# A change to a kernel

A Trainium2 kernel in Tile for eight cores. Each change is traced through the code before it is run; then its result is given, and at the end why.

## The inputs

From the reference program:

~~~python
kernel_name = 'mk_adj_preln_d2_adj_512_86c548'
def setup_float32(seed: int = 0):
    np.random.seed(seed)
    _w = jnp.asarray
    def _rec_inputs():
        import jax
        import jax.numpy as jnp
        _gk = jax.random.key(0)
        x = -0.0003929 + 0.9999 * jax.random.normal(jax.random.fold_in(_gk, 1), (32, 512, 512), jnp.float32)
        _w = (1.0 + jnp.arange(512, dtype=jnp.float32)) ** -0.5
        _w = _w / _w.mean()
        _pij = jnp.clip(0.0078125 * _w[:, None] * _w[None, :], 0.0, 1.0)
        _a = jax.random.uniform(jax.random.fold_in(_gk, 2), (512, 512)) < _pij
        _a = jnp.logical_or(_a, jnp.eye(512, dtype=bool))
        _af = _a.astype(jnp.float32)
        _af = _af * jax.random.uniform(jax.random.fold_in(_gk, 3), (512, 512), jnp.float32, 0.05, 1)
        adj = _af
        return x, adj
    x, adj = _rec_inputs()
    def _L0_gnn_setup():
        import jax, jax.numpy as jnp
        import numpy as np
        B, N, D, O = (8, 4096, 512, 512)
        key = jax.random.key(0)
        k1, k2, k3, k4 = jax.random.split(key, 4)
        x = jax.random.normal(k1, (B, N, D), dtype=jnp.float32)
        adj = jax.random.uniform(k2, (N, N), dtype=jnp.float32)
        weight = jax.random.normal(k3, (D, O), dtype=jnp.float32) * 0.02
        bias = jax.random.normal(k4, (O,), dtype=jnp.float32) * 0.02
        return {'x': x, 'adj': adj, 'weight': weight, 'bias': bias}
    _L0_gnn_all = _L0_gnn_setup()
    _L0_gnn_in = {k: v for k, v in _L0_gnn_all.items() if k in ('weight', 'bias', )}
    del _L0_gnn_all
    def _L1_gnn_setup():
        import jax, jax.numpy as jnp
        import numpy as np
        B, N, D, H = (4, 2048, 512, 8)
        HD = D // H
        key = jax.random.key(0)
        ks = jax.random.split(key, 10)
        x = jax.random.normal(ks[0], (B, N, D), dtype=jnp.float32)
        adj = (jax.random.uniform(ks[1], (N, N)) < 0.1).astype(jnp.float32)
        s = 1.0 / np.sqrt(D)
        Wq = jax.random.normal(ks[2], (D, D), dtype=jnp.float32) * s
        Wk = jax.random.normal(ks[3], (D, D), dtype=jnp.float32) * s
        Wv = jax.random.normal(ks[4], (D, D), dtype=jnp.float32) * s
        Wo = jax.random.normal(ks[5], (D, D), dtype=jnp.float32) * s
        bq = jnp.zeros((D,), jnp.float32)
        bk = jnp.zeros((D,), jnp.float32)
        bv = jnp.zeros((D,), jnp.float32)
        bo = jnp.zeros((D,), jnp.float32)
        return {'x': x, 'adj': adj, 'Wq': Wq, 'bq': bq, 'Wk': Wk, 'bk': bk, 'Wv': Wv, 'bv': bv, 'Wo': Wo, 'bo': bo}
    _L1_gnn_all = _L1_gnn_setup()
    _L1_gnn_in = {k: v for k, v in _L1_gnn_all.items() if k in ('Wq', 'bq', 'Wk', 'bk', 'Wv', 'bv', 'Wo', 'bo', )}
    del _L1_gnn_all
    return {
        "x": x,
        "adj": adj,
        "L0_gnn_weight": _L0_gnn_in["weight"],
        "L0_gnn_bias": _L0_gnn_in["bias"],
        "L1_gnn_Wq": _L1_gnn_in["Wq"],
        "L1_gnn_bq": _L1_gnn_in["bq"],
        "L1_gnn_Wk": _L1_gnn_in["Wk"],
        "L1_gnn_bk": _L1_gnn_in["bk"],
        "L1_gnn_Wv": _L1_gnn_in["Wv"],
        "L1_gnn_bv": _L1_gnn_in["bv"],
        "L1_gnn_Wo": _L1_gnn_in["Wo"],
        "L1_gnn_bo": _L1_gnn_in["bo"],
    }
def setup_inputs():
    return {k: jnp.asarray(v).astype(jnp.bfloat16) for k, v in setup_float32(0).items()}
~~~

## The kernel

This version passes the check below.

~~~python
from concourse import mybir
from concourse.masks import make_identity
from concourse.libnrt import PhysicalAddress, get_dma_mask_from_physical, logical_to_physical_core_id
FP32 = mybir.dt.float32
BF16 = mybir.dt.bfloat16
ACT = mybir.ActivationFunctionType
ALU = mybir.AluOpType
AX = mybir.AxisListType
P = 128
T = 4
N = 512
H = 8
HD = 64
NB = 4
EPS = 1e-5
def input_shard_spec():
    return {"x": (("core_a", "core_b", "hbm"), None, None)}
def kernel(tc, ins, outs):
    from contextlib import ExitStack
    nc = tc.nc
    x, adj, out = ins["x"], ins["adj"], outs[0]
    with ExitStack() as stack:
        pool = lambda name, bufs, **k: stack.enter_context(tc.tile_pool(name=name, bufs=bufs, **k))
        const = pool("const", 1)
        one = pool("one", 1)
        work = pool("work", 2)
        small = pool("small", 3)
        ppool = pool("pp", 12)
        xpool = pool("xx", 3)
        psS = stack.enter_context(tc.psum_pool(name="psS", bufs=2))
        psM = stack.enter_context(tc.psum_pool(name="psM", bufs=3))
        psO = stack.enter_context(tc.psum_pool(name="psO", bufs=1))
        xs = [const.tile([P, T, N], BF16, name=f"xt{b}") for b in range(NB)]
        x_v = [x[b, :, :].rearrange("(t p) d -> p t d", p=P) for b in range(NB)]
        adj_n = const.tile([P, T, N], BF16, name="adj_n")
        adj_v = adj[:, :].rearrange("(t p) m -> p t m", p=P)
        W = {}
        def load_w(k, eng):
            w = const.tile([P, T, N], BF16, name="w_" + k)
            eng.dma_start(out=w[:], in_=ins[k][:, :].rearrange("(t p) o -> p t o", p=P))
            W[k] = w
        x_tile = lambda t, eng: eng.dma_start(out=xs[0][:, t, :], in_=x_v[0][:, t, :])
        x_tile(0, nc.sync)
        x_tile(2, nc.scalar)
        x_tile(1, nc.sync)
        x_tile(3, nc.scalar)
        nc.sync.dma_start(out=adj_n[:, 0:2, :], in_=adj_v[:, 0:2, :])
        nc.scalar.dma_start(out=adj_n[:, 2:4, :], in_=adj_v[:, 2:4, :])
        b0 = const.tile([P, N], BF16, name="b0")
        load_w("L0_gnn_weight", nc.sync)
        nc.scalar.dma_start(out=b0[:], in_=ins["L0_gnn_bias"][:].partition_broadcast(P))
        load_w("L1_gnn_Wq", nc.sync)
        load_w("L1_gnn_Wk", nc.sync)
        load_w("L1_gnn_Wv", nc.sync)
        nc.sync.dma_start(out=xs[1][:], in_=x_v[1])
        load_w("L1_gnn_Wo", nc.sync)
        bo = const.tile([P, N], BF16, name="bo")
        nc.sync.dma_start(out=bo[:], in_=ins["L1_gnn_bo"][:].partition_broadcast(P))
        nc.sync.dma_start(out=xs[2][:], in_=x_v[2])
        nc.sync.dma_start(out=xs[3][:], in_=x_v[3])
        pid = nc.sync.partition_id()
        ident = const.tile([P, P], BF16, name="ident")
        make_identity(nc, ident[:])
        halves = const.tile([P, T], FP32, name="halves")
        nc.gpsimd.memset(halves[:], -0.5)
        bcol = const.tile([P, 3, T], BF16, name="bcol")
        for i, k in enumerate(("L1_gnn_bq", "L1_gnn_bk", "L1_gnn_bv")):
            nc.gpsimd.dma_start(out=bcol[:, i, :], in_=ins[k][:].rearrange("(t p) -> p t", p=P))
        bcf = const.tile([P, 3, T], FP32, name="bcf")
        zeros = const.tile([P, N], BF16, name="zeros")
        nc.vector.memset(zeros[:], 0.0)
        ones = const.tile([1, P], BF16, name="ones")
        nc.vector.memset(ones[:], 1.0)
        now = [0.0]
        pend = []
        seq = [0]
        def at(dt, fn):
            seq[0] += 1
            pend.append((now[0] + dt, seq[0], fn))
        def adv(dt):
            end = now[0] + dt
            while True:
                due = [e for e in pend if e[0] <= end]
                if not due:
                    break
                e = min(due, key=lambda e: e[:2])
                pend.remove(e)
                now[0] = max(now[0], e[0])
                e[2]()
            now[0] = end
        done = set()
        def need(*keys):
            for k in keys:
                while k not in done:
                    adv(0.1)
        def flush():
            while pend:
                adv(1.0)
        adjT = const.tile([P, T, N], BF16, name="adjT")
        ET = const.tile([P, T, N], BF16, name="ET")
        bo2 = const.tile([P, N], FP32, name="bo2")
        vaug = []
        for i in range(2):
            v = const.tile([P, T, H, HD + 1], BF16, name=f"vaug{i}")
            nc.gpsimd.memset(v[:, :, :, HD : HD + 1], 1.0)
            vaug.append(v)
        def transpose4(dst, src, evac):
            ps = psM.tile([P, T, P], BF16, name="mm")
            for c in range(T):
                nc.tensor.transpose(ps[:, c, :], src[:, c * P : (c + 1) * P], ident[:])
            adv(0.3)
            evac(dst, ps[:])
        def group(lhs, rhs, evac, i):
            ps = psM.tile([P, N], FP32, name="mm")
            for c in range(T):
                nc.tensor.matmul(ps[:], lhs(c, i), rhs(c), start=c == 0, stop=c == T - 1)
            adv(1.06)
            evac(i, ps)
        e_n = one.tile([P, T, N], BF16, name="e_n")
        m_n = xpool.tile([P, T, N], FP32, name="x2")
        nmxs = {}
        def mask_rows(t):
            amax = small.tile([P, 1], FP32, name="amax")
            nc.vector.tensor_reduce(out=amax[:], in_=adj_n[:, t, :], axis=AX.X, op=ALU.max)
            nc.vector.tensor_scalar(m_n[:, t, :], adj_n[:, t, :], -1.0, 1e9, ALU.add, ALU.mult)
            nmxs[t] = small.tile([P, 1], FP32, name="nmx", bufs=4)
            nc.vector.tensor_scalar(nmxs[t][:], amax[:], -1.0, -1e9, ALU.add, ALU.mult)
        def mask_exp(t):
            nc.scalar.activation(e_n[:, t, :], m_n[:, t, :], ACT.Exp, bias=nmxs[t][:])
        def mask_T(t):
            transpose4(ET[:, :, t * P : (t + 1) * P], e_n[:, t, :], nc.vector.tensor_copy)
        def make_bo2():
            bvb = const.tile([P, T, P], BF16, name="bvb")
            nc.vector.tensor_copy(bvb[:], bcol[:, 2, :].unsqueeze(2).to_broadcast([P, T, P]))
            group(
                lambda c, i: bvb[:, c, :],
                lambda c: W["L1_gnn_Wo"][:, c, :],
                lambda i, ps: nc.vector.tensor_tensor(bo2[:], ps[:], bo[:], ALU.add),
                0,
            )
        def ln_tile(src):
            st = small.tile([P, 6], FP32, name="st", bufs=8)
            mv = small.tile([P, 2], FP32, name="mv", bufs=8)
            nc.vector.bn_stats(st[:], src)
            nc.vector.bn_aggr(mv[:], st[:])
            ve = small.tile([P, 1], FP32, name="ve", bufs=8)
            nc.vector.tensor_scalar(ve[:], mv[:, 1:2], EPS, None, ALU.add)
            rs = small.tile([P, 1], FP32, name="rs", bufs=8)
            nc.gpsimd.tensor_tensor(rs[:], ve[:], halves[:, 0:1], ALU.pow)
            return mv, rs
        hs, xbs, yTs, hns, hTs, qs, ks, ys, oTs = ({} for _ in range(9))
        def tile_of(d, b, name, pool=None):
            if b not in d:
                d[b] = (pool or one).tile([P, T, N], BF16, name=name)
            return d[b]
        def ln1(b, t):
            xt = xs[b]
            h = tile_of(hs, b, "h", work)
            mv, rs = ln_tile(xt[:, t, :])
            nm = small.tile([P, 1], FP32, name="nm", bufs=8)
            def mid():
                nc.vector.scalar_tensor_tensor(nm[:], mv[:, 0:1], -1.0, rs[:], ALU.mult, ALU.mult)
            def fin():
                nc.scalar.activation(h[:, t, :], xt[:, t, :], ACT.Relu, scale=rs[:], bias=nm[:])
                done.add(("h", b, t))
            at(2.0, mid)
            at(3.4, fin)
        def add_b0(b, t):
            if t == 0:
                xbs[b] = xpool.tile([P, T, N], FP32, name="x2")
            nc.gpsimd.tensor_tensor(xbs[b][:, t, :], xs[b][:, t, :], b0[:], ALU.add)
        def add_bo2(b, t):
            nc.gpsimd.tensor_tensor(xbs[b][:, t, :], xbs[b][:, t, :], bo2[:], ALU.add)
        def yT_(b, i):
            yT = tile_of(yTs, b, "yT")
            need(*(("h", b, t) for t in range(T)))
            h = hs[b]
            group(lambda c, i: h[:, c, i * P : (i + 1) * P], lambda c: adjT[:, c, :], lambda i, ps: nc.scalar.copy(yT[:, i, :], ps[:]), i)
        def L0_(b, i):
            hn = tile_of(hns, b, "hn")
            xb, yT = xbs[b], yTs[b]
            def evac(i, ps):
                nc.vector.tensor_tensor(xb[:, i, :], ps[:], xb[:, i, :], ALU.add)
                mv, rs = ln_tile(xb[:, i, :])
                def fin():
                    nc.vector.tensor_scalar(hn[:, i, :], xb[:, i, :], mv[:, 0:1], rs[:], ALU.subtract, ALU.mult)
                    done.add(("hn", b, i))
                at(2.4, fin)
            group(lambda c, i: yT[:, c, i * P : (i + 1) * P], lambda c: W["L0_gnn_weight"][:, c, :], evac, i)
        def hT_(b, t):
            need(("hn", b, t))
            hT = tile_of(hTs, b, "hT")
            transpose4(hT[:, :, t * P : (t + 1) * P], hns[b][:, t, :], lambda d, s: nc.scalar.activation(d, s, ACT.Relu))
        def qk_(b, i, j, on_dve):
            z = tile_of((qs, ks)[j], b, "qT" if j == 0 else "kT", work)
            w = W["L1_gnn_Wq" if j == 0 else "L1_gnn_Wk"]
            hT = hTs[b]
            def evac(i, ps):
                if on_dve:
                    nc.vector.tensor_scalar(z[:, i, :], ps[:], bcf[:, j, i : i + 1], None, ALU.add)
                else:
                    nc.scalar.activation(z[:, i, :], ps[:], ACT.Identity, bias=bcf[:, j, i : i + 1])
            group(lambda c, i: w[:, c, i * P : (i + 1) * P], lambda c: hT[:, c, :], evac, i)
        def q_(b, i):
            qk_(b, i, 0, False)
        def k_(b, i):
            qk_(b, i, 1, False)
        def v_(b, i):
            v, hT = vaug[b % 2], hTs[b]
            group(
                lambda c, i: hT[:, c, i * P : (i + 1) * P],
                lambda c: W["L1_gnn_Wv"][:, c, :],
                lambda i, ps: nc.vector.tensor_copy(v[:, i, :, 0:HD], ps[:].rearrange("p (h d) -> p h d", h=H)),
                i,
            )
        def scores(b, s):
            hp, kt2 = s // 2, s % 2
            qT, kT = qs[b], ks[b]
            tiles = []
            for kt in (2 * kt2, 2 * kt2 + 1):
                ps = psS.tile([P, 2, N], FP32, name="S")
                for i in range(2):
                    sl = slice(i * HD, (i + 1) * HD)
                    nc.tensor.matmul(ps[:, i, :], kT[sl, hp, kt * P : (kt + 1) * P], qT[sl, hp, :], start=True, stop=True, tile_position=(i * HD, 0))
                tiles.append((kt, ps))
            adv(0.65)
            for n, (kt, ps) in enumerate(tiles):
                pe = work.tile([P, 2, N], BF16, name="pe", bufs=3)
                nc.scalar.activation(pe[:], ps[:], ACT.Exp, scale=0.125)
                pt = ppool.tile([P, 2, N], BF16, name="pt")
                pts.setdefault((b, hp), []).append(pt)
                def mult(pe=pe, pt=pt, kt=kt):
                    nc.vector.tensor_tensor(pt[:], pe[:], ET[:, kt, :].unsqueeze(1).to_broadcast([P, 2, N]), ALU.mult)
                    done.add(("p", b, hp, kt))
                at(1.2 + 0.95 * n, mult)
        def av(b, hd):
            need(*(("p", b, hd // 2, kt) for kt in range(T)))
            v, on, pt = vaug[b % 2], ons[b], pts[b, hd // 2]
            po = psO.tile([P, T, HD + 1], FP32, name="O")
            for qt in range(T):
                for kt in range(T):
                    nc.tensor.matmul(po[:, qt, :], pt[kt][:, hd % 2, qt * P : (qt + 1) * P], v[:, kt, hd, :], start=kt == 0, stop=kt == T - 1)
            adv(0.7)
            ri = small.tile([P, T, 1], FP32, name="ri")
            nc.vector.reciprocal(ri[:], po[:, :, HD : HD + 1])
            nc.vector.tensor_tensor(on[:, :, hd, :], po[:, :, 0:HD], ri[:].to_broadcast([P, T, HD]), ALU.mult)
        def av_half(b, hp, qh):
            need(*(("p", b, hp, kt, qh) for kt in range(T)))
            v, on, pt = vaug[b % 2], ons[b], pts[b, hp, qh]
            po = psO.tile([P, 2, 2, HD + 1], FP32, name="O")
            for i in range(2):
                for j in range(2):
                    for kt in range(T):
                        nc.tensor.matmul(
                            po[:, i, j, :], pt[kt // 2][:, i, kt % 2, j * P : (j + 1) * P], v[:, kt, 2 * hp + i, :], start=kt == 0, stop=kt == T - 1
                        )
            adv(0.7)
            ri = small.tile([P, 2, 2, 1], FP32, name="ri")
            nc.vector.reciprocal(ri[:], po[:, :, :, HD : HD + 1])
            nc.vector.tensor_tensor(
                on[:, 2 * qh : 2 * qh + 2, 2 * hp : 2 * hp + 2, :].rearrange("p q h d -> p h q d"),
                po[:, :, :, 0:HD],
                ri[:].to_broadcast([P, 2, 2, HD]),
                ALU.mult,
            )
        def scores_half(b, hp, qh):
            qT, kT = qs[b], ks[b]
            sets = []
            Q = N // 2
            for kt2 in range(2):
                ps = psS.tile([P, 2, 2, Q], FP32, name="S")
                for j in range(2):
                    kt = 2 * kt2 + j
                    for i in range(2):
                        sl = slice(i * HD, (i + 1) * HD)
                        nc.tensor.matmul(ps[:, i, j, :], kT[sl, hp, kt * P : (kt + 1) * P], qT[sl, hp, qh * Q : (qh + 1) * Q], start=True, stop=True, tile_position=(i * HD, 0))
                sets.append((kt2, ps))
            adv(0.65)
            for n, (kt2, ps) in enumerate(sets):
                pe = work.tile([P, 2, 2, Q], BF16, name="pe", bufs=3)
                nc.scalar.activation(pe[:], ps[:], ACT.Exp, scale=0.125)
                pt = ppool.tile([P, 2, 2, Q], BF16, name="pt")
                pts.setdefault((b, hp, qh), []).append(pt)
                def mult(pe=pe, pt=pt, kt2=kt2):
                    nc.vector.tensor_tensor(
                        pt[:], pe[:], ET[:, 2 * kt2 : 2 * kt2 + 2, qh * Q : (qh + 1) * Q].unsqueeze(1).to_broadcast([P, 2, 2, Q]), ALU.mult
                    )
                    for kt in (2 * kt2, 2 * kt2 + 1):
                        done.add(("p", b, hp, kt, qh))
                at(1.2 + 0.95 * n, mult)
        def oT_(b, t):
            oT = tile_of(oTs, b, "oT")
            transpose4(oT[:, :, t * P : (t + 1) * P], ons[b][:, t, :, :].rearrange("p h d -> p (h d)"), nc.scalar.copy)
        def Wo_(b, i):
            y = tile_of(ys, b, "y", work)
            oT, xb = oTs[b], xbs[b]
            group(
                lambda c, i: oT[:, c, i * P : (i + 1) * P],
                lambda c: W["L1_gnn_Wo"][:, c, :],
                lambda i, ps: nc.vector.tensor_tensor(y[:, i, :], ps[:], xb[:, i, :], ALU.add),
                i,
            )
        pieces = [(b, t, t + 2) for b in range(NB - 1) for t in (0, 2)] + [(NB - 1, t, t + 1) for t in range(T)]
        every = {(b, t0): nc.dram_tensor(f"every{b}_{t0}", [8, t1 - t0, P, N], BF16) for b, t0, t1 in pieces}
        phys_of = [[logical_to_physical_core_id(r, k, trn_type="TRN2") for r in range(128)] for k in range(2)]
        def send(b, t0, t1):
            y = ys[b]
            dst = every[b, t0]
            sem = cc.sems[pieces.index((b, t0, t1))]
            for arm in tc.SwitchCoreId([E.Pool], n=256):
                rank = arm.logical % 8
                target = phys_of[arm.node_id_4 & 1][arm.logical - rank]
                mask = get_dma_mask_from_physical(arm.pa.phys, target)
                if rank:
                    pa = PhysicalAddress.from_phys(target)
                    cc.remote_dma(
                        dst[rank, :, :, :].rearrange("t p d -> p t d"),
                        y[:, t0:t1, :],
                        remote_sem=sem,
                        pid=pa.pnc,
                        routing_id=pa.rid,
                        dma_engine_mask=mask,
                    )
                else:
                    cc.wait_entry_barrier(synchronizes=[])
                    total = 0
                    for k in range(1, 8):
                        total += bin(get_dma_mask_from_physical(phys_of[arm.node_id_4 & 1][arm.logical + k], target)).count("1")
                    cc.wait_inc(sem, total, acquire=[dst[:, :, :, :]])
            outv = out[:, :, :].rearrange("(r b) (t p) d -> b r t p d", b=NB, p=P)[b]
            nc.sync.dma_start(out=outv[0, t0:t1, :, :].rearrange("t p d -> p t d"), in_=y[:, t0:t1, :], cond=pid == 0)
            return dst, outv
        def store(b, t0, t1, sent):
            dst, outv = sent
            n = t1 - t0
            nc.sync.dma_start(
                out=outv[1:8, t0:t1, :, :].rearrange("r t p d -> r (t p d)"),
                in_=dst[1:8, :, :, :].rearrange("r t p d -> r (t p d)"),
                cond=pid == 0,
            )
        E = mybir.EngineType
        ons, pts = {}, {}
        n_ = lambda f, *idx: [(f, 1, i) for i in idx]
        b_ = lambda f, *idx: [(f, 0, i) for i in idx]
        p_ = lambda f, *idx: [(f, -1, i) for i in idx]
        cc = stack.enter_context(
            tc.collective(replica_groups=[list(range(8))], shared_outs=[e[:, :, :, :] for e in every.values()], sems=len(pieces))
        )
        def ship(b, t0, t1):
            sent = send(b, t0, t1)
            store(b, t0, t1, sent)
        def S_(b, i):
            scores(b, i)
        def av_(b, hd):
            av(b, hd)
        def ln1_(b, i):
            ln1(b, i)
        def x0_(b, i):
            add_b0(b, i)
        def x2_(b, i):
            add_bo2(b, i)
        def ship_(b, i):
            at(0.8, lambda: ship(b, i, i + 2))
        def bo2_(b, i):
            if b == 0:
                make_bo2()
        def window(b, plan):
            for f, d, i in plan:
                if 0 <= b + d < NB:
                    f(b + d, i)
        PLAN = (
            p_(av_, 6) + b_(v_, 0) + b_(S_, 0) + n_(x0_, 0) + b_(v_, 1, 2) + p_(av_, 7) + b_(v_, 3)
            + b_(S_, 1) + b_(bo2_, 0) + n_(x0_, 1) + b_(q_, 1) + p_(oT_, 0, 1) + b_(x2_, 0, 1) + b_(k_, 1) + p_(oT_, 2, 3)
            + b_(S_, 2) + n_(x0_, 2) + b_(av_, 0) + p_(Wo_, 0, 1) + p_(ship_, 0) + b_(q_, 2) + b_(x2_, 2, 3)
            + b_(S_, 3) + n_(x0_, 3) + b_(av_, 1) + b_(k_, 2) + n_(yT_, 0, 1)
            + b_(S_, 4) + [(ln1_, 2, 0)] + b_(av_, 2) + n_(yT_, 2, 3) + b_(q_, 3)
            + b_(S_, 5) + [(ln1_, 2, 1)] + b_(av_, 3) + b_(k_, 3) + n_(L0_, 0, 1)
            + b_(S_, 6) + [(ln1_, 2, 2)] + b_(av_, 4) + n_(L0_, 2, 3)
            + b_(S_, 7) + [(ln1_, 2, 3)] + b_(av_, 5) + n_(hT_, 0, 1) + p_(Wo_, 2) + n_(hT_, 2, 3) + p_(Wo_, 3) + p_(ship_, 2)
            + n_(q_, 0) + n_(k_, 0)
        )
        FIRST = [(ln1_, 1, i) for i in range(T)]
        def hS(b, i):
            scores_half(b, i % T, i // T)
        def avA(b, hp):
            av_half(b, hp, 0)
        def avB(b, hp):
            av_half(b, hp, 1)
        def tail_(b, i):
            at(0.8, lambda: ship(b, i, i + 1))
        LAST = (
            p_(av_, 6) + b_(v_, 0) + b_(hS, 0) + b_(x2_, 0, 1) + b_(q_, 1) + p_(av_, 7) + b_(k_, 1)
            + b_(v_, 1) + b_(hS, 1) + b_(x2_, 2, 3) + b_(v_, 2) + p_(oT_, 0, 1) + b_(v_, 3) + p_(oT_, 2, 3) + p_(Wo_, 0)
            + b_(avA, 0) + p_(Wo_, 1) + p_(ship_, 0) + b_(q_, 2) + b_(k_, 2)
            + p_(Wo_, 2) + b_(hS, 2) + b_(avA, 1) + p_(Wo_, 3) + p_(ship_, 2) + b_(q_, 3) + b_(k_, 3)
            + b_(hS, 3) + b_(avA, 2) + b_(hS, 4) + b_(avA, 3) + b_(hS, 5) + b_(oT_, 0, 1) + b_(avB, 0)
            + b_(Wo_, 0) + b_(tail_, 0) + b_(hS, 6) + b_(Wo_, 1) + b_(tail_, 1) + b_(avB, 1)
            + b_(hS, 7) + b_(avB, 2, 3) + b_(oT_, 2, 3)
            + b_(Wo_, 2) + b_(tail_, 2) + b_(Wo_, 3) + b_(tail_, 3)
        )
        def dummy(n):
            ps = psM.tile([P, N], FP32, name="mm")
            for _ in range(n):
                nc.tensor.matmul(ps[:], zeros[:, 0:P], zeros[:], start=True, stop=True)
        def startup():
            h = tile_of(hs, 0, "h", work)
            yT = tile_of(yTs, 0, "yT")
            hn = tile_of(hns, 0, "hn")
            x2 = xbs[0] = xpool.tile([P, T, N], FP32, name="x2")
            def chain(src, relu):
                st = [small.tile([P, 6], FP32, name="st", bufs=8) for _ in range(T)]
                mv = [small.tile([P, 2], FP32, name="mv", bufs=8) for _ in range(T)]
                ve = [small.tile([P, 1], FP32, name="ve", bufs=8) for _ in range(T)]
                rs = [small.tile([P, 1], FP32, name="rs", bufs=8) for _ in range(T)]
                nm = [small.tile([P, 1], FP32, name="nm", bufs=8) for _ in range(T)]
                for t in range(T + 2):
                    if t < T:
                        nc.vector.bn_stats(st[t][:], src(t))
                        nc.vector.bn_aggr(mv[t][:], st[t][:])
                        nc.vector.tensor_scalar(ve[t][:], mv[t][:, 1:2], EPS, None, ALU.add)
                        nc.gpsimd.tensor_tensor(rs[t][:], ve[t][:], halves[:, 0:1], ALU.pow)
                    u = t - 1
                    if 0 <= u < T:
                        nc.vector.scalar_tensor_tensor(nm[u][:], mv[u][:, 0:1], -1.0, rs[u][:], ALU.mult, ALU.mult)
                        relu(u, rs[u][:], nm[u][:])
            dummy(12)
            for t in range(T):
                ps = psM.tile([P, T, P], BF16, name="mm")
                for c in range(T):
                    nc.tensor.transpose(ps[:, c, :], adj_n[:, t, c * P : (c + 1) * P], ident[:])
                if t < 2:
                    nc.scalar.copy(adjT[:, :, t * P : (t + 1) * P], ps[:])
                else:
                    at(0, lambda t=t, ps=ps: nc.vector.tensor_copy(adjT[:, :, t * P : (t + 1) * P], ps[:]))
            chain(
                lambda t: xs[0][:, t, :],
                lambda t, rs, nm: nc.scalar.activation(h[:, t, :], xs[0][:, t, :], ACT.Relu, scale=rs, bias=nm),
            )
            adv(0)
            for t in range(T):
                mask_rows(t)
            pss = [psS.tile([P, 2, N], FP32, name="S") for _ in range(2)]
            for c in range(T):
                for i in range(T):
                    nc.tensor.matmul(pss[i // 2][:, i % 2, :], h[:, c, i * P : (i + 1) * P], adjT[:, c, :], start=c == 0, stop=c == T - 1)
            for i in range(T):
                (nc.vector.tensor_copy if i % 2 else nc.scalar.copy)(yT[:, i, :], pss[i // 2][:, i % 2, :])
            for t in range(T):
                mask_exp(t)
            l0 = [psM.tile([P, N], FP32, name="mm") for _ in range(2)]
            l0s = psS.tile([P, 2, N], FP32, name="S")
            l0 = [l0[0][:], l0[1][:], l0s[:, 0, :], l0s[:, 1, :]]
            for i in range(T):
                nc.tensor.matmul(l0[i], ident[:], xs[0][:, i, :], start=True, stop=False)
                nc.tensor.matmul(l0[i], ones[:], b0[0:1, :], start=False, stop=False)
                for c in range(T):
                    nc.tensor.matmul(l0[i], yT[:, c, i * P : (i + 1) * P], W["L0_gnn_weight"][:, c, :], start=False, stop=c == T - 1)
            chain(
                lambda t: l0[t],
                lambda t, rs, nm: nc.scalar.activation(hn[:, t, :], l0[t], ACT.Relu, scale=rs, bias=nm),
            )
            for t in range(T):
                done.add(("hn", 0, t))
            nc.vector.tensor_copy(bcf[:], bcol[:])
            for t in range(T):
                mask_T(t)
                nc.vector.tensor_copy(x2[:, t, :], l0[t])
                hT_(0, t)
            q_(0, 0)
            k_(0, 0)
        with tc.manual_schedule(engines={E.PE, E.DVE, E.Activation, E.Pool}):
            startup()
            for b in range(NB):
                ons[b] = work.tile([P, T, H, HD], BF16, name="on")
                if b == 0:
                    plan = list(PLAN)
                    marks = [k for k, e in enumerate(plan) if e[0] is S_][:T]
                    for t, k in reversed(list(enumerate(marks))):
                        plan.insert(k + 1, FIRST[t])
                    window(b, plan)
                else:
                    window(b, PLAN if b < NB - 1 else LAST)
            flush()
~~~

## The check

Each version is built for the chip and then run in the instruction-level simulator with its race detector on. The run must end, and the outputs must be finite and agree with the reference within bounds. A version can fail by a data race, a semaphore race, a deadlock, NaN or inf, wrong values, a read of memory that it has not written, or a refusal by the build. The simulator fills memory that was never written with NaN and refuses most reads of bytes that still belong to an earlier tile. Tile gives a tile its slot at its first write; tiles of one tag take their slots in the order in which the code first writes them, while other ready work may be reordered; a deadlock over slots is found when the kernel is built. The race detector takes semaphore waits and drains, with what follows from them, as order. Queue order serves between TensorE's matmuls and transposes, except in the row-tile case below; on another engine it does not order a compute instruction's write after an earlier compute instruction's read, whatever the distance. It also counts as data races, when nothing orders them, two engines on one PSUM bank and 32-partition quadrant, reads included; two matmuls from different row tiles of one tiling mode into one bank and quadrant; and two Pool instructions in which different Q7 cores both read or both write the same 16 partitions, the cores being counted from each operand's start partition. A wait on an engine's compute instruction covers its earlier compute instructions. Most reads of SBUF or PSUM bytes last written under another tensor's name are refused, padding included.

## Change 1, to the kernel above

~~~diff
--- before.py
+++ after.py
@@ -129,24 +129,25 @@
             nc.scalar.activation(e_n[:, t, :], m_n[:, t, :], ACT.Exp, bias=nmxs[t][:])
         def mask_T(t):
             transpose4(ET[:, :, t * P : (t + 1) * P], e_n[:, t, :], nc.vector.tensor_copy)
+        bvb = const.tile([P, T, P], BF16, name="bvb")
         def make_bo2():
-            bvb = const.tile([P, T, P], BF16, name="bvb")
-            nc.vector.tensor_copy(bvb[:], bcol[:, 2, :].unsqueeze(2).to_broadcast([P, T, P]))
             group(
                 lambda c, i: bvb[:, c, :],
                 lambda c: W["L1_gnn_Wo"][:, c, :],
                 lambda i, ps: nc.vector.tensor_tensor(bo2[:], ps[:], bo[:], ALU.add),
                 0,
             )
-        def ln_tile(src):
-            st = small.tile([P, 6], FP32, name="st", bufs=8)
-            mv = small.tile([P, 2], FP32, name="mv", bufs=8)
-            nc.vector.bn_stats(st[:], src)
-            nc.vector.bn_aggr(mv[:], st[:])
-            ve = small.tile([P, 1], FP32, name="ve", bufs=8)
-            nc.vector.tensor_scalar(ve[:], mv[:, 1:2], EPS, None, ALU.add)
-            rs = small.tile([P, 1], FP32, name="rs", bufs=8)
-            nc.gpsimd.tensor_tensor(rs[:], ve[:], halves[:, 0:1], ALU.pow)
+        def ln_pair(srcs):
+            st = small.tile([P, 2, 6], FP32, name="st2", bufs=4)
+            mv = small.tile([P, 2, 2], FP32, name="mv2", bufs=4)
+            ve = small.tile([P, 2], FP32, name="ve2", bufs=4)
+            rs = small.tile([P, 2], FP32, name="rs2", bufs=4)
+            for j in range(2):
+                nc.vector.bn_stats(st[:, j, :], srcs[j])
+            for j in range(2):
+                nc.vector.bn_aggr(mv[:, j, :], st[:, j, :])
+            nc.vector.tensor_scalar(ve[:], mv[:, :, 1], EPS, None, ALU.add)
+            nc.gpsimd.tensor_tensor(rs[:], ve[:], halves[:, 0:2], ALU.pow)
             return mv, rs
         hs, xbs, yTs, hns, hTs, qs, ks, ys, oTs = ({} for _ in range(9))
         def tile_of(d, b, name, pool=None):
@@ -156,15 +157,16 @@
         def ln1(b, t):
             xt = xs[b]
             h = tile_of(hs, b, "h", work)
-            mv, rs = ln_tile(xt[:, t, :])
-            nm = small.tile([P, 1], FP32, name="nm", bufs=8)
+            mv, rs = ln_pair([xt[:, t + j, :] for j in range(2)])
+            nm = small.tile([P, 2], FP32, name="nm2", bufs=4)
             def mid():
-                nc.vector.scalar_tensor_tensor(nm[:], mv[:, 0:1], -1.0, rs[:], ALU.mult, ALU.mult)
-            def fin():
-                nc.scalar.activation(h[:, t, :], xt[:, t, :], ACT.Relu, scale=rs[:], bias=nm[:])
-                done.add(("h", b, t))
-            at(2.0, mid)
-            at(3.4, fin)
+                nc.vector.scalar_tensor_tensor(nm[:], mv[:, :, 0], -1.0, rs[:], ALU.mult, ALU.mult)
+            def fin(j):
+                nc.scalar.activation(h[:, t + j, :], xt[:, t + j, :], ACT.Relu, scale=rs[:, j : j + 1], bias=nm[:, j : j + 1])
+                done.add(("h", b, t + j))
+            at(3.0, mid)
+            at(4.5, lambda: fin(0))
+            at(6.0, lambda: fin(1))
         def add_b0(b, t):
             if t == 0:
                 xbs[b] = xpool.tile([P, T, N], FP32, name="x2")
@@ -181,11 +183,14 @@
             xb, yT = xbs[b], yTs[b]
             def evac(i, ps):
                 nc.vector.tensor_tensor(xb[:, i, :], ps[:], xb[:, i, :], ALU.add)
-                mv, rs = ln_tile(xb[:, i, :])
-                def fin():
-                    nc.vector.tensor_scalar(hn[:, i, :], xb[:, i, :], mv[:, 0:1], rs[:], ALU.subtract, ALU.mult)
-                    done.add(("hn", b, i))
-                at(2.4, fin)
+                if i % 2 == 0:
+                    return
+                mv, rs = ln_pair([xb[:, i - 1, :], xb[:, i, :]])
+                def fin(j):
+                    nc.vector.tensor_scalar(hn[:, i - 1 + j, :], xb[:, i - 1 + j, :], mv[:, j, 0:1], rs[:, j : j + 1], ALU.subtract, ALU.mult)
+                    done.add(("hn", b, i - 1 + j))
+                at(2.6, lambda: fin(0))
+                at(2.7, lambda: fin(1))
             group(lambda c, i: yT[:, c, i * P : (i + 1) * P], lambda c: W["L0_gnn_weight"][:, c, :], evac, i)
         def hT_(b, t):
             need(("hn", b, t))
@@ -370,16 +375,15 @@
                     f(b + d, i)
         PLAN = (
             p_(av_, 6) + b_(v_, 0) + b_(S_, 0) + n_(x0_, 0) + b_(v_, 1, 2) + p_(av_, 7) + b_(v_, 3)
-            + b_(S_, 1) + b_(bo2_, 0) + n_(x0_, 1) + b_(q_, 1) + p_(oT_, 0, 1) + b_(x2_, 0, 1) + b_(k_, 1) + p_(oT_, 2, 3)
+            + b_(S_, 1) + [(ln1_, 2, 0)] + n_(x0_, 1) + b_(q_, 1) + b_(k_, 1) + p_(oT_, 0, 1) + b_(bo2_, 0) + b_(x2_, 0, 1) + p_(oT_, 2, 3)
             + b_(S_, 2) + n_(x0_, 2) + b_(av_, 0) + p_(Wo_, 0, 1) + p_(ship_, 0) + b_(q_, 2) + b_(x2_, 2, 3)
-            + b_(S_, 3) + n_(x0_, 3) + b_(av_, 1) + b_(k_, 2) + n_(yT_, 0, 1)
-            + b_(S_, 4) + [(ln1_, 2, 0)] + b_(av_, 2) + n_(yT_, 2, 3) + b_(q_, 3)
-            + b_(S_, 5) + [(ln1_, 2, 1)] + b_(av_, 3) + b_(k_, 3) + n_(L0_, 0, 1)
-            + b_(S_, 6) + [(ln1_, 2, 2)] + b_(av_, 4) + n_(L0_, 2, 3)
-            + b_(S_, 7) + [(ln1_, 2, 3)] + b_(av_, 5) + n_(hT_, 0, 1) + p_(Wo_, 2) + n_(hT_, 2, 3) + p_(Wo_, 3) + p_(ship_, 2)
+            + b_(S_, 3) + [(ln1_, 2, 2)] + n_(x0_, 3) + b_(av_, 1) + b_(k_, 2) + n_(yT_, 0, 1)
+            + b_(S_, 4) + b_(av_, 2) + n_(yT_, 2, 3) + b_(q_, 3)
+            + b_(S_, 5) + b_(av_, 3) + n_(L0_, 0) + b_(k_, 3) + n_(L0_, 1)
+            + b_(S_, 6) + n_(L0_, 2) + b_(av_, 4) + n_(L0_, 3) + n_(hT_, 0, 1)
+            + b_(S_, 7) + b_(av_, 5) + p_(Wo_, 2, 3) + n_(hT_, 2, 3) + p_(ship_, 2)
             + n_(q_, 0) + n_(k_, 0)
         )
-        FIRST = [(ln1_, 1, i) for i in range(T)]
         def hS(b, i):
             scores_half(b, i % T, i // T)
         def avA(b, hp):
@@ -389,10 +393,10 @@
         def tail_(b, i):
             at(0.8, lambda: ship(b, i, i + 1))
         LAST = (
-            p_(av_, 6) + b_(v_, 0) + b_(hS, 0) + b_(x2_, 0, 1) + b_(q_, 1) + p_(av_, 7) + b_(k_, 1)
-            + b_(v_, 1) + b_(hS, 1) + b_(x2_, 2, 3) + b_(v_, 2) + p_(oT_, 0, 1) + b_(v_, 3) + p_(oT_, 2, 3) + p_(Wo_, 0)
-            + b_(avA, 0) + p_(Wo_, 1) + p_(ship_, 0) + b_(q_, 2) + b_(k_, 2)
-            + p_(Wo_, 2) + b_(hS, 2) + b_(avA, 1) + p_(Wo_, 3) + p_(ship_, 2) + b_(q_, 3) + b_(k_, 3)
+            p_(av_, 6) + b_(v_, 0) + b_(hS, 0) + b_(x2_, 0, 1) + p_(av_, 7) + b_(q_, 1) + p_(oT_, 0, 1) + b_(k_, 1) + p_(oT_, 2, 3)
+            + b_(hS, 1) + b_(x2_, 2, 3) + p_(Wo_, 0, 1) + p_(ship_, 0) + b_(v_, 1) + p_(Wo_, 2, 3) + p_(ship_, 2) + b_(v_, 2, 3)
+            + b_(avA, 0) + b_(q_, 2) + b_(k_, 2) + b_(avA, 1)
+            + b_(hS, 2) + b_(q_, 3) + b_(k_, 3)
             + b_(hS, 3) + b_(avA, 2) + b_(hS, 4) + b_(avA, 3) + b_(hS, 5) + b_(oT_, 0, 1) + b_(avB, 0)
             + b_(Wo_, 0) + b_(tail_, 0) + b_(hS, 6) + b_(Wo_, 1) + b_(tail_, 1) + b_(avB, 1)
             + b_(hS, 7) + b_(avB, 2, 3) + b_(oT_, 2, 3)
@@ -462,22 +466,18 @@
             for t in range(T):
                 done.add(("hn", 0, t))
             nc.vector.tensor_copy(bcf[:], bcol[:])
+            nc.vector.tensor_copy(bvb[:], bcol[:, 2, :].unsqueeze(2).to_broadcast([P, T, P]))
             for t in range(T):
                 mask_T(t)
                 nc.vector.tensor_copy(x2[:, t, :], l0[t])
                 hT_(0, t)
+                if t % 2 == 0:
+                    ln1(1, t)
             q_(0, 0)
             k_(0, 0)
         with tc.manual_schedule(engines={E.PE, E.DVE, E.Activation, E.Pool}):
             startup()
             for b in range(NB):
                 ons[b] = work.tile([P, T, H, HD], BF16, name="on")
-                if b == 0:
-                    plan = list(PLAN)
-                    marks = [k for k, e in enumerate(plan) if e[0] is S_][:T]
-                    for t, k in reversed(list(enumerate(marks))):
-                        plan.insert(k + 1, FIRST[t])
-                    window(b, plan)
-                else:
-                    window(b, PLAN if b < NB - 1 else LAST)
+                window(b, PLAN if b < NB - 1 else LAST)
             flush()
~~~

### Trace

1. Hunks in order.
 - `bvb` becomes a const tile made outside `make_bo2`; its copy leaves that function.
 - `ln_tile` becomes `ln_pair`, with tags `st2`, `mv2`, `ve2`, `rs2`, four buffers each, shapes [P,2,6], [P,2,2], [P,2], [P,2].
 - `ln1` handles rows t and t+1, tag `nm2`, events at 3.0, 4.5, 6.0.
 - `L0_` evac returns on even i and normalises i-1 and i on odd i.
 - `PLAN` is reordered, `ln1_` called with 0 and 2 only; `FIRST` goes.
 - `LAST` is reordered.
 - `startup` gains the `bvb` copy and `ln1(1, t)` for t = 0, 2; the splicing loop goes.

2. `bvb`. Writer: `nc.vector.tensor_copy(bvb[:], bcol[:, 2, :].unsqueeze(2)...)` in `startup`, after the `bcf` copy from the same `bcol`. First read: `group` in `make_bo2`, window 0. The bytes are written under that name before the read, and the const pool held a tile of this size before. Closed.

3. `ln_pair` operands. `bn_stats` writes `st[:, j, :]`, six fp32, and `bn_aggr` reads those six and writes two: the per-row shapes are as before. `mv[:, :, 1]` is [P,2] with step 2, matching `ve` [P,2]. The Pool `pow` takes `ve[:]` and `halves[:, 0:2]`; `halves` is [P,4], all set to -0.5. No PSUM operand reaches Pool: the sources are `xs` or `xb`, and Pool sees only `ve`. In `mid`, `mv[:, :, 0]` and `rs[:]` are both [P,2] from partition 0, so the two SBUF inputs start in one quadrant. The scalars `rs[:, j : j + 1]`, `nm[:, j : j + 1]` and `mv[:, j, 0:1]` are [P,1] fp32. The Trainium skill (VectorE) asks two pointer scalars of one instruction to share a dtype; they do.

4. Do the closures pick the right rows? `fin(j)` in `ln1` uses t+j: t=0 gives 0,1, and t=2 gives 2,3. In `L0_`, i=1 gives rows 0,1 and i=3 gives 2,3. Each `evac` or `ln1` call has its own `fin`, `mv`, `rs`, so `lambda: fin(0)` binds the right ones.

5. Does every `need` end? `yT_` needs `("h", b, 0..3)`. For b=1: `startup` calls `ln1(1, 0)` and `ln1(1, 2)`. For b=2 and 3: `[(ln1_, 2, 0)]` and `[(ln1_, 2, 2)]` in windows 0 and 1. Window 2 would give b=4, cut by `0 <= b + d < NB`. `hT_` needs `("hn", b, t)`: rows 0,1 come from the events after `L0_ 1`, and rows 2,3 after `L0_ 3`. In PLAN `n_(hT_, 0, 1)` follows `L0_ 3` and `n_(hT_, 2, 3)` follows S_7. All keys have an event in `pend`, or are already in `done`, before they are needed, and `adv(0.1)` reaches the events.

6. Does the bunching overrun the four-buffer tags? Pairs per window: S_1, S_3, L0_1, L0_3. Even if the two more from `startup` met the one at S_1, that would make three live, since the startup events end by 7.8 and S_3 comes many groups later. `nm2` is written first in `mid`, in call order, and only `ln1` uses it. No tile's first write depends on a reader emitted after a fifth tile.

7. `h`, two slots. Order of first writes: h0 in `startup`, h1 at startup+4.5, h2 about 4.5 after S_1 of window 0, h3 in window 1. Is h2 before h1 possible? S_1 itself comes after the two closing groups and `v_` work, so its event time is later. h2 takes h0's slot, last read by the startup matmuls. h3 takes h1's slot, last read by `n_(yT_, 2, 3)` of window 0. Closed.

8. `hT`, one slot, now rewritten earlier: `n_(hT_, 0, 1)` precedes S_7. Readers of hT[b] are `v_`, `q_`, `k_` of b; the last are `b_(q_, 3)` in the S_4 line and `b_(k_, 3)` between the L0 rows of S_5. Both are issued before `hT_ 0`. S_7's matmuls read qT and kT only. `hn`, one slot: hn[b+1] is written after hT_(b) was transposed, one window before. `yT`: L0_(b) reads precede yT_(b+1). Closed.

9. PLAN data order. S_2 uses hp1: q_1 and k_1 stand in the S_1 line. S_4 uses hp2: q_2 at S_2, k_2 at S_3. S_6 uses hp3: q_3 at S_4, k_3 at S_5. `av_0` needs v 0 to 3, all in the S_0 line. `b_(bo2_, 0)` stands before `b_(x2_, 0, 1)`, so Pool reads a written `bo2`. `p_(oT_, 0, 1)` follows `p_(av_, 7)`; `p_(Wo_, 2, 3)` follows oT 0 to 3 and precedes ship 2.

10. `xb`. Even L0 rows are now normalised one row later. Could `add_bo2` change a row first? `x2_` of b+1 runs in the next window; both `hn` events have been forced by `need` in `hT_` of this one. `x0_ 0..3` of b+1 all precede `L0_`. The x2 tag's order is m_n, xb0, xb1, xb2, xb3 on three slots: xb3 is first written in window 2 on xb0's slot, last read by `Wo_(0, 3)` in window 1.

11. `pt`, twelve slots; tile n reuses n-12. In a window S_6's tile 12 reuses tile 0, read by av_0 and av_1 at S_2 and S_3. The next window's S_0 (16) reuses 4, read by av_2 and av_3; S_2 (20) reuses 8, read by av_4 and av_5; S_4 (24) reuses 12, read by av_6 and av_7 early in that window. LAST: hS_2 (52) reuses 40, freed by av_5; hS_4 (56) reuses 44, freed by av_6 and av_7; hS_6 (60) reuses 48, read by avA_0; hS_7 (62) reuses 50, read by avA_1. Every reader on PE is issued earlier.

12. `pe`, three slots, with mults at 1.2 and 2.15 after the scores. The shortest gaps: hS_2 to hS_3 has q_3 and k_3, 2.12 plus 0.65 = 2.77. S_2 at b=0 has av_0 0.7 and q_2 1.06, plus 0.65 = 2.41. Both exceed 2.15, so the mults are issued before the next Exp.

13. LAST data order. hS_1 follows q_1 and k_1. avA_0 follows v_0, v_1, v_2, v_3 and hS_0. avA_1 follows hS_1. hS_2 follows q_2 and k_2; hS_3 follows q_3 and k_3. `p_(Wo_, ...)` follows all of oT(2). oT(3) is first written after hS_5, after Wo_(2, 3). The v writes go to vaug[1], while `p_(av_, ...)` reads vaug[0].

14. Ships. For batches 0 to 2 the order per batch stays (b,0), (b,2); the semaphore comes from `pieces.index`. In LAST ship 0 fires 0.8 later, within `v_ 1`, after Wo 0 and 1; ship 2 follows Wo 3. `y` has two slots: y[3] takes y[1]'s, shipped in window 2.

15. Startup in-order queues. DVE now waits for the xs[1] load inside the mask loop, while PSUM l0 tiles are held. Does that load wait on anything here? It is a plain sync load into a const tile, issued ahead. Pool's `pow` waits only on DVE's `ve`; `mid` comes later through `at`. No cycle.

16. Names: `ln_tile` and `FIRST` have no remaining user; `chain` keeps the old small tags. Space grows by under 1 KiB.

17. Every suspicion closed. The riskiest new access is the early `hT_` rewrite of a one-slot tile before S_7; `b_(k_, 3)`, issued in the S_5 line, closes it. The forecast is a pass, with residual doubt over timing and slot behaviour at build.

Verdict before the run: it passes the check (chance of passing: 88 in 100).

### Result

The version passed the check.

## Why change 1 passed

A near version read memory that it had not written, or went out of bounds:

~~~text
concourse.bass_interp.WorkerFailure: Worker process crashed during simulation: 1 (exit code 1), 2 (exit code 1), 3 (exit code 1), 4 (exit code 1), 5 (exit code 1), 6 (exit code 1), 7 (exit code 1), 8 (exit code 1)
Worker 1 raised RuntimeError: Attempt to read data for sbuf tensor bo2_169 (id: 26) accessed memory that's uninitialized
(The other workers' errors are in this exception's `raised`, and on stderr.)
~~~

From that version to this one:

~~~diff
--- before.py
+++ after.py
@@ -376,5 +376,5 @@
         PLAN = (
             p_(av_, 6) + b_(v_, 0) + b_(S_, 0) + n_(x0_, 0) + b_(v_, 1, 2) + p_(av_, 7) + b_(v_, 3)
-            + b_(S_, 1) + [(ln1_, 2, 0)] + n_(x0_, 1) + b_(q_, 1, ) + b_(k_, 1) + p_(oT_, 0, 1) + b_(x2_, 0, 1) + b_(bo2_, 0) + p_(oT_, 2, 3)
+            + b_(S_, 1) + [(ln1_, 2, 0)] + n_(x0_, 1) + b_(q_, 1) + b_(k_, 1) + p_(oT_, 0, 1) + b_(bo2_, 0) + b_(x2_, 0, 1) + p_(oT_, 2, 3)
             + b_(S_, 2) + n_(x0_, 2) + b_(av_, 0) + p_(Wo_, 0, 1) + p_(ship_, 0) + b_(q_, 2) + b_(x2_, 2, 3)
             + b_(S_, 3) + [(ln1_, 2, 2)] + n_(x0_, 3) + b_(av_, 1) + b_(k_, 2) + n_(yT_, 0, 1)
~~~

The easiest place to break was the `bo2` tile. It is written only by `make_bo2`, on its `tensor_tensor(bo2[:], ps[:], bo[:], ALU.add)`, and read only by `add_bo2` on Pool. `bo2_` does this once, in window 0, so plan order alone decides whether the first read sees data.

The change moves `b_(bo2_, 0)` behind `p_(oT_, 0, 1)` but keeps it before `b_(x2_, 0, 1)`. `group` issues its evacuation before returning, so the write precedes the Pool reads in the code, and Tile's dependency tracking makes the reads wait for it.

The near version had `b_(x2_, 0, 1) + b_(bo2_, 0)`. In window 0 `add_bo2(0, 0)` then came first, with no earlier writer to wait for, and the run stopped with "sbuf tensor bo2_169 ... memory that's uninitialized". Those two terms are the only order that differs.

The rule is in the check: a version can fail by a read of memory that it has not written. Tile's tracking of read-after-write follows the order in which the code traces instructions, so it cannot mend a read placed ahead of its write.

`bvb`, the operand of `make_bo2`, is now filled in `startup`, before window 0. The move of its copy therefore opens no second gap of this kind.

On a chip. No chip run of this version is shown, and a pass in the simulator leaves that open.

The trace in hindsight. The forecast was right. Step 9 decided it: `bo2_` stands before `x2_`, "so Pool reads a written `bo2`"; step 2 closed `bvb`. Step 17 named the `hT` rewrite as riskiest, while the near run broke at `bo2`.

Step 12 is false: "The shortest gaps" and "Both exceed 2.15, so the mults are issued before the next Exp". In LAST, `b_(hS, 3) + b_(avA, 2) + b_(hS, 4)` gives 0.7 + 0.65 = 1.35, so the second mult, at 2.15, is still pending at the next Exp. It stays safe because the second `pe` of hS_4 reuses, with three slots, the first `pe` of hS_3, whose mult is due at 1.2.

The pass settles step 17's doubt over slots at build, and timing in the simulator.

To carry over. When a hand-ordered plan is reshuffled, check for each tile written once that its writer still stands before its first reader in the first window. With rotating slots, compare each reuse with the reader of the exact slot it takes.
